# A change to a kernel

A Trainium2 kernel in raw Bass. Each change is traced through the code before it is run; then its result is given, and at the end why.

## The inputs

The reference program's inputs, by name, type and shape:

~~~text
x: float32 [2, 512, 1024]
ctx_4096: float32 [2, 1024, 1024]
g_xattn: float32 [2]
g_ffn: float32 [2]
L0_xattn_x1_scale: float32 [1]
L0_xattn_x1_zp: float32 [1]
L0_xattn_x2_scale: float32 [1]
L0_xattn_x2_zp: float32 [1]
L0_ffn_W_org: float32 [1024, 1024]
L0_ffn_lora_down: float32 [8, 1024, 64]
L0_ffn_lora_up: float32 [8, 64, 1024]
L0_ffn_lora_keys: float32 [8, 128]
L0_ffn_Wq: float32 [128, 1024]
L1_xattn_Wq: float32 [1024, 1024]
L1_xattn_Wk: float32 [1024, 256]
L1_xattn_Wv: float32 [1024, 256]
L1_xattn_Wo: float32 [1024, 1024]
L1_ffn_gate_w: float32 [1025, 3]
L1_ffn_gate_b: float32 [3]
L1_ffn_w1: float32 [3, 1024, 1024]
L1_ffn_b1: float32 [3, 1024]
L1_ffn_w2: float32 [3, 1024, 1024]
L1_ffn_b2: float32 [3, 1024]
~~~

## The kernel

This version passes the check below. Parts that the changes do not touch are left out, as marked.

~~~python
from contextlib import ExitStack
import numpy as np
import concourse.bass as bass
from concourse import mybir
F32 = mybir.dt.float32
BF16 = mybir.dt.bfloat16
I32 = mybir.dt.int32
ALU = mybir.AluOpType
ACT = mybir.ActivationFunctionType
AX = mybir.AxisListType
P = 128
B, S, D = 2, 512, 1024
SC = 1024
KT = D // P
TT = B * S // P
TB = S // P
HALF = 512
E_LORA, R_LORA, K_LORA = 8, 64, 128
ER = E_LORA * R_LORA
JT = ER // P
HEADS, KV_HEADS, HD = 32, 8, 32
REP = HEADS // KV_HEADS
KVD = KV_HEADS * HD
GROUPS = B * KV_HEADS
STEPS = REP * SC // P
EXPERTS, TOPK = 3, 2
SLOTS = B * TOPK
VISION = int(S * 0.3)
# ... lines 29 to 35 left out
SC_S1, SC_Z1, SC_S2, SC_Z2, SC_GX, SC_GF, SC_GB, SC_GL = 0, 1, 2, 3, 4, 6, 8, 11
N_SC = 14
RING_E = 4
CHUNKS = [("T", 0, k) for k in range(KT)] + [("T", 1, k) for k in range(4)]
for _k, _n in ((4, (0, 1)), (5, (2,)), (6, (3,)), (7, (4, 5))):
    CHUNKS += [("N", 0, n) for n in _n] + [("T", 1, _k)]
# ... lines 42 to 49 stand in the diff
Q_TURN = 14
Q_KEYS = 3
LEAD = 20
ROWS = REP * TB
TURN_AT = 16
ROW_LO_AT = 18
# ... lines 56 to 70 left out
def ds(i, n):
    return bass.ds(i * n, n)
def per_tile(v):
    return v[:, :].rearrange("p (k n) -> p k n", k=KT)
def xt_tile(xt, t, i):
    return per_tile(xt)[:, 4 * i:4 * i + 4, ds(t, P)]
def build(nc, x, ctx_nat, ctx_t, wts, lora_q, lora_keys, scalars, gate_w, w1, b1, w2, b2, out):
    with ExitStack() as ctx:
        def sb(name, shape, dt):
            return ctx.enter_context(nc.sbuf_tensor(name, shape, dt))
        def sem(name):
            return ctx.enter_context(nc.semaphore(name))
        X = sb("X", [P, TT * D], F32)
        XTh = sb("XTh", [P, KT * TT * P], BF16)
        XTl = sb("XTl", [P, KT * TT * P], BF16)
# ... lines 86 to 89 left out
        stage_c = [sb(f"stage_c{i}", [P, D], F32) for i in range(2)]
        xn = [sb(f"xn{i}", [P, D], F32) for i in range(2)]
        identf = sb("identf", [P, P], F32)
        identb = sb("identb", [P, P], BF16)
        onesf = sb("onesf", [P, P], F32)
        onesb = sb("onesb", [P, P], BF16)
        zero = sb("zero", [P, 1], F32)
# ... lines 97 to 100 left out
        qc = sb("qc", [P, 8], F32)
        stats = [sb(f"stats{i}", [P, 2, 6], F32) for i in range(2)]
        mv = [sb(f"mv{i}", [P, 2], F32) for i in range(2)]
        lnv = [sb(f"lnv{i}", [P, 7], F32) for i in range(2)]
        p_total = sb("p_total", [P, S], F32)
        carrier = sb("carrier", [P, 1], F32)
# ... lines 107 to 112 stand in the diff
        cvec = sb("cvec", [P, B * JT], F32)
        mxp = [sb(f"mxp{i}", [P, REP, TB, 2], F32) for i in range(2)]
        mxc = sb("mxc", [P, ROWS], F32)
        row_h = sb("row_h", [ROWS, P], BF16)
        row_l = sb("row_l", [ROWS, P], BF16)
        gwf = sb("gwf", [P, KT * EXPERTS], F32)
# ... lines 119 to 122 left out
        AM = sb("AM", [P, B, 2, TB], F32)
# ... lines 124 to 138 left out
        XQ = XTl
        XQT = R[2]
        ring = [st[:, :] for st in stage_c] + [XTh[:, :].bitcast(F32)[:, i * D:(i + 1) * D] for i in range(RING - 2)]
        kb = [[R[1][:, b * half_r + i * 2 * SC:b * half_r + (i + 1) * 2 * SC] for i in range(2)] for b in range(B)]
        junk_q = R[1][:, half_r:half_r + D]
        CB = R[1][:, 0:half_r].bitcast(F32).rearrange("p (b n) -> p b n", b=B)
        org_h, org_l = R[2], R[3]
# ... lines 146 to 152 stand in the diff
        PB = [R[5 * (i // 2)][:, :].bitcast(F32)[:, (i % 2) * REP * S:(i % 2 + 1) * REP * S] for i in range(4)]
        QS = [R[1][:, i * REP * S:(i + 1) * REP * S] for i in range(3)]
        KS = [R[1][:, 3 * REP * S + i * SC:3 * REP * S + (i + 1) * SC] for i in range(2)] + [stage_c[1][:, 0:S].bitcast(BF16)]
        VS = [stage_c[1][:, S + i * KT * HD:S + (i + 1) * KT * HD] for i in range(2)]
        PS = [R[4][:, :].bitcast(F32)[:, i * REP * S:(i + 1) * REP * S] for i in range(2)] + [stage_pair[:, :]]
        o_raw = [stage_c[0][:, i * S:(i + 1) * S] for i in range(2)]
        p_sum = p_total[:, :]
        nat_h, nat_l = (xn[1][:, :].bitcast(BF16)[:, i * D:(i + 1) * D] for i in range(2))
        rec, onat = xn[1][:, 0:S], xn[1][:, S:]
        w1_h, w1_l, w2_h, w2_l = R[0], R[1], R[2], R[3]
        hid = R[5][:, :].bitcast(F32)
        b2b = xn[0]
        junk = V[:, 0:D // 2].bitcast(BF16)
        stage_e = stage_w + stage_c
        bank = [ctx.enter_context(nc.psum_tensor(f"bank{i}", [P, HALF], F32)) for i in range(8)]
        bank_b = [b[:, :].bitcast(BF16) for b in bank]
        k_scr = nc.dram_tensor("k_scr", [B, 2, KVD, SC], BF16, kind="Internal").ap()
        q_scr = nc.dram_tensor("q_scr", [KT, B, 2, P, S], BF16, kind="Internal").ap()
# ... lines 171 to 175 left out
        lqw_in = sem("lqw_in")
# ... lines 177 to 203 left out
        cb_done = sem("cb_done")
# ... lines 205 to 207 left out
        nat_mm = sem("nat_mm")
        x_up = sem("x_up")
        nat_hi = sem("nat_hi")
        nat_lo = sem("nat_lo")
        hi_t = [sem(f"hi_t{t}") for t in range(TT)]
        lo_t = [sem(f"lo_t{t}") for t in range(TT)]
# ... lines 214 to 221 stand in the diff
        co_step = sem("co_step")
        co_exp = sem("co_exp")
        cv_done = sem("cv_done")
        h_mm = sem("h_mm")
        h_hi = sem("h_hi")
        h_lo = sem("h_lo")
# ... lines 228 to 275 left out
        def o_cols(g):
            b, kv = divmod(g, KV_HEADS)
            return slice(kv * D + b * S, kv * D + (b + 1) * S)
# ... lines 279 to 285 left out
        def _(sp):
# ... lines 287 to 299 left out
            def load_x(t):
                sp.dma_start(X[:, t * D:(t + 1) * D], x[t]).then_inc(x_in[t], 16)
# ... lines 302 to 310 left out
            sp.dma_start(keys[:, :], lora_keys).then_inc(const_in, 16)
# ... lines 312 to 340 left out
            sp.dma_start(LQW[:, :], lora_q).then_inc(lqw_in, 16)
# ... lines 342 to 344 left out
            def queries_out(b, c):
                sp.wait_ge(q_lo, KT * b + c + 1)
                for part, src in enumerate((qb_h, qb_l)):
                    sp.dma_start(q_scr[c, bass.ds(b, 1), part].rearrange("o p s -> (o p) s"),
                                 src[:, (c % 4) * S:(c % 4 + 1) * S]).then_inc(q_out[c % 4], 16)
            def keys_in(g):
                b, kv = divmod(g, KV_HEADS)
                for row, part in ((0, 0), (32, 1), (64, 0)):
                    sp.dma_start(KS[g % 3][row:row + HD, :],
                                 k_scr[b, part, ds(kv, HD), :]).then_inc(qk_in[g % 3], 16)
# ... lines 355 to 391 left out
            def load_expert(n, w, e, first, last):
                for c in range(first, last):
                    if n + c - N_WT >= RING_E:
                        sp.wait_ge(wt_done, n + c - RING_E + 1)
                    sp.dma_start(stage_e[(n + c - N_WT) % RING_E][:, :],
                                 w[bass.ds(e, 1), c].rearrange("o p n -> (o p) n")).then_inc(expert_in(n + c)[0], 16)
# ... lines 398 to 402 left out
            for s in range(SLOTS):
# ... lines 404 to 407 left out
                else:
                    sp.wait_ge(eo_done, 2 * TB * s)
                sp.dma_start(b2b[:, :], b2[bass.ds(e, 1), :].to_broadcast([P, D])).then_inc(b2_in, 16)
# ... lines 411 to 416 left out
        def _(pool):
            pool.memset(zero[:, :], 0.0).then_inc(made, 1)
            pool.memset(identf[:, :], 0.0).then_inc(made, 1)
            pool.memset(onesf[:, :], 1.0).then_inc(made, 1)
# ... lines 421 to 423 left out
            def split(n, stage, hi, lo):
                pool.wait_ge(w_in[stage], 16 * ((n - stage) // 2 + 1) if isinstance(n, int) else 8 * n - 8 * stage + 16)
                pool.tensor_tensor(hi, stage_w[stage][:, :], zero[:, :].to_broadcast([P, D]), ALU.add).then_inc(wt_hi, 1)
                pool.wait_ge(wt_hi, n + 1)
                pool.tensor_tensor(lo, stage_w[stage][:, :], hi, ALU.subtract).then_inc(wt_done, 1)
            def split_group(name, hi, lo):
                first, count = WT_AT[name], dict(WT_LAYOUT)[name]
                with pool.Fori(0, count // 2) as i:
                    for j in range(2):
                        at_col = bass.ds(i * (2 * D) + j * D, D)
                        split(first + 2 * i + j, j, hi[:, at_col], lo[:, at_col])
            for i in range(2):
                half = ds(i, HALF)
                pool.wait_ge((w_first, w_in[0])[i], 16)
                pool.tensor_tensor(kv_h[:, half], stage_w[0][:, half], zero[:, :].to_broadcast([P, HALF]),
                                   ALU.add).then_inc((kv_first, wt_hi)[i], 1)
# ... lines 440 to 443 left out
                pool.tensor_tensor(kv_l[:, half], stage_w[0][:, half], kv_h[:, half],
                                   ALU.subtract).then_inc((kv_first, wt_done)[i], 1)
            for n in range(1, 4):
                split(n, n % 2, kv_h[:, ds(n, D)], kv_l[:, ds(n, D)])
            pool.wait_ge(kv_step, B * KT)
            def add_columns(b):
                pool.wait_ge(cb_done, 2 * (b + 1))
                for t in range(b * TB, (b + 1) * TB):
                    pool.wait_ge(x_row, t + 1)
                    xt = X[:, t * D:(t + 1) * D]
                    pool.tensor_tensor(xt, xt, CB[:, b, :], ALU.add).then_inc(x_pre, 1)
            def split_down(i):
                split(WT_AT["down"] + i, i % 2, down_h[:, ds(i, D)], down_l[:, ds(i, D)])
            add_columns(0)
# ... lines 458 to 467 stand in the diff
            pool.wait_ge(x_pre, TT)
            split_group("up", up_h, up_l)
            pool.wait_ge(nat_mm, TT)
            split_group("org", org_h, org_l)
            pool.wait_ge(h_mm, B * JT)
            split_group("q", q_h, q_l)
            pool.wait_ge(nat_mm, 2 * TT)
            def stage_values(g):
# ... lines 476 to 479 left out
                pool.tensor_copy(VS[g % 2].rearrange("p (t n) -> p t n", t=KT), src[:, :, ds(kv, HD)]).then_inc(vs_done, 1)
# ... lines 481 to 488 left out
            def divided_lo(g):
                cols = o_cols(g)
                pool.wait_ge(o_hi, g + 1)
                pool.tensor_tensor(XTl[:, cols], onat, XTh[:, cols], ALU.subtract).then_inc(o_lo, 1)
            for slot in range(4):
                pool.wait_ge(q_out[slot], 16 * 2 * B * KT // 4)
            for g in range(GROUPS):
                for j in range(KT // 2):
# ... lines 497 to 503 left out
                    pool.tensor_tensor(PS[(0, 1, 2, 1)[j]], PB[2 * j % 4], PB[2 * j % 4 + 1], ALU.add).then_inc(p_add, 1)
                    if j % 2 == 1:
                        pool.wait_ge(p_add, 4 * g + j + 1)
                        pool.dma_start(PS[j - 1], PS[1], accum_op=ALU.add).then_inc(ps_sum[j // 2], 16)
# ... lines 508 to 516 left out
            for n in range(N_WT, N_WT + 2 * KT * SLOTS):
                hi, lo = ((w1_h, w1_l), (w2_h, w2_l))[(n - N_WT) // KT % 2]
                cols = ds((n - N_WT) % KT, D)
# ... lines 520 to 523 left out
                pool.tensor_tensor(lo[:, cols], stage_e[(n - N_WT) % RING_E][:, :], hi[:, cols],
                                   ALU.subtract).then_inc(wt_done, 1)
        @block.tensor
        def _(pe):
            pe.wait_ge(madeb, 2)
            def triple(outs, ah, al, bh, bl, first, last):
                for a, bs in ((ah, bh), (ah, bl), (al, bh)):
                    for o, m in zip(outs, bs):
                        mm = pe.matmul(o, a, m, start=first and a is ah and bs is bh,
                                       stop=last and a is al)
                return mm
            def kv_tile(k, first, again, begin=False):
# ... lines 536 to 539 left out
                for m in range(2):
                    if again:
                        pe.wait_ge(k_lo, 2 * (m + 1))
                    for a, r in ((kv_h, ct_h), (kv_h, ct_l), (kv_l, ct_h)):
# ... lines 544 to 551 left out
                        for h in range(2):
                            mm = pe.matmul(bank[2 * m + h][:, :], w(a, m * P, P), c(r, h * HALF, HALF),
                                           start=first and a is kv_h and r is ct_h, stop=False, skip_group_check=True)
                for t in range(KT):
                    if again and t % 2 == 0:
                        pe.wait_ge((v_act, v_dve)[t // 4], t // 2 % 2 + 1)
                    for a, r in ((ct_h, kv_h), (ct_h, kv_l), (ct_l, kv_h)):
                        mm = pe.matmul(bank[4 + t // 2][:, (t % 2) * KVD:(t % 2 + 1) * KVD], c(a, t * P, P),
                                       w(r, KVD, KVD), start=first and t % 2 == 0 and a is ct_h and r is kv_h,
                                       stop=False, skip_group_check=True)
                return mm
            def keys_values(b):
                for k in range(KT):
# ... lines 565 to 569 left out
                    mm = kv_tile(k, k == 0, b > 0 and k == 0, begin)
                    mm.then_inc(kv_step, 1)
# ... lines 572 to 575 left out
            def column_sums(b):
                for h in range(2):
                    for k in range(KT):
                        mm = pe.matmul(bank[4 + 2 * b + h][:, :], onesb[:, :],
                                       Q2[b][:, k * D + h * HALF:k * D + (h + 1) * HALF], start=k == 0, stop=k == KT - 1)
                mm.then_inc(cs_mm, 1)
            def pair(m):
                return bank[2 * (m % 2)], bank[2 * (m % 2) + 1]
            def turn_behind(n, par):
                pe.wait_ge(xn_done, TT + n + 1)
                pe.wait_ge(t_lo, 2 * n)
                for k in range(KT):
                    mm = pe.transpose(bank[4 + k // 4][:, (k % 4) * P:(k % 4 + 1) * P], xn[par][:, k * P:(k + 1) * P],
                                      identf[:, :])
                mm.then_inc(turned, 1)
            def quantised_tile(t):
                pe.wait_ge(xq_t[t], 16)
                if t >= 2:
                    pe.wait_ge(x_up, 2 * (t - 1))
                for h in range(2):
                    for k in range(KT):
                        mm = pe.matmul(pair(t)[h][:, :], XQT[:, k * D + t * P:k * D + (t + 1) * P],
# ... lines 598 to 618 stand in the diff
                    mm = triple([bank[H_BANK[u]][:, :]], down_h[:, k * ER + j * P:k * ER + (j + 1) * P],
                                down_l[:, k * ER + j * P:k * ER + (j + 1) * P],
                                [XTh[:, k * D + b * S:k * D + (b + 1) * S]], [XTl[:, k * D + b * S:k * D + (b + 1) * S]],
                                k == 0, k == KT - 1)
                mm.then_inc(h_mm, 1)
            pe.wait_ge(c_done, CHUNKS.index(("N", 0, KT - 1)) + 1)
# ... lines 625 to 627 left out
            pe.wait_ge(k_lo, 8)
            for t in range(2):
                quantised_tile(t)
            pe.wait_ge(c_done, len(CHUNKS))
            column_sums(1)
            quantised_tile(2)
# ... lines 634 to 648 stand in the diff
            lora_hidden(0)
            pe.wait_ge(x_up, 2 * (TT - 1))
# ... lines 651 to 670 stand in the diff
                pe.wait_ge(x_up, 2 * (m - 1))
                outs = [bank[2 * par][:, :], bank[2 * par + 1][:, :]]
                for k in range(KT):
                    cols = bass.ds(k * D + t * P, P)
                    mm = triple(outs, XTh[:, cols], XTl[:, cols],
                                [w_h[:, k * D + h * HALF:k * D + (h + 1) * HALF] for h in range(2)],
                                [w_l[:, k * D + h * HALF:k * D + (h + 1) * HALF] for h in range(2)],
                                k == 0, k == KT - 1 and not lora)
                if lora:
                    if isinstance(t, int) and t == 0:
                        pe.wait_ge(h_lo, B * JT)
                    for j in range(JT):
                        cols = bass.ds(j * D + t * P, P)
                        mm = triple(outs, HT_h[:, cols], HT_l[:, cols],
                                    [up_h[:, j * D + h * HALF:j * D + (h + 1) * HALF] for h in range(2)],
                                    [up_l[:, j * D + h * HALF:j * D + (h + 1) * HALF] for h in range(2)],
                                    False, j == JT - 1)
                mm.then_inc(nat_mm, 1)
# ... lines 689 to 692 left out
            def query_item(item, steps=()):
# ... lines 694 to 696 left out
                for k in range(KT):
# ... lines 698 to 702 left out
                    w, r = slice(k * D + c * P, k * D + (c + 1) * P), slice(b * S + k * D, b * S + k * D + S)
                    mm = triple([bank[Q_BANKS[item % 4]][:, :]], q_h[:, w], q_l[:, w], [XTh[:, r]], [XTl[:, r]],
                                k == 0, k == KT - 1)
                mm.then_inc(q_mm, 1)
            def first_queries():
                pe.wait_ge(wt_done, WT_AT["o"])
                rows_in_place(1, range(TB))
                for item in range(Q_EARLY):
                    query_item(item)
            pe.wait_ge(cv_done, 4)
            pe.wait_ge(h_lo, JT + 1)
            pe.wait_ge(wt_done, WT_AT["q"])
            for t in range(TT):
                token_tile(TT + t, t, t % 2, org_h, org_l, True)
            first_queries()
            pe.wait_ge(x_up, 4 * TT)
            def score_step(u):
                g, n = divmod(u, STEPS)
                h, qt, kh = n // 8, n // 2 % 4, n % 2
                if u >= 3:
                    pe.wait_ge(s_max, u - 2)
                pe.matmul(bank[s_bank(u)][:, :], QS[g % 3][0:96, h * S + qt * P:h * S + (qt + 1) * P],
# ... lines 725 to 730 left out
            def over_keys(out_bank, weights, probs, first, last):
                for h in range(REP):
                    mm = pe.matmul(out_bank[h * HD:(h + 1) * HD, :], weights, probs[:, h * S:(h + 1) * S],
                                   start=first, stop=last)
                return mm
# ... lines 736 to 743 left out
            def total(g, j):
# ... lines 745 to 747 left out
                over_keys(bank[6], onesf[:, 0:HD], PS[2 * j], j == 0, j == 1).then_inc(one_mm, 1)
            def loaded(g):
                pe.wait_ge(qk_in[g % 3], 96 * (g // 3 + 1))
            def output_part(t, k, first, last):
                outs = [bank[2 * (t % 2)][:, :], bank[2 * (t % 2) + 1][:, :]]
                cols = slice(k * D + t * P, k * D + (t + 1) * P)
                a = (XTh, XTh, XTl)
                b = (o_h, o_l, o_h)
                for n in range(first, last):
                    h, i = n % 2, n // 2
                    mm = pe.matmul(outs[h], a[i][:, cols], b[i][:, k * D + h * HALF:k * D + (h + 1) * HALF],
                                   start=k == 0 and i == 0, stop=k == KT - 1 and i == 2)
                return mm
            def output_tile(t):
                pe.wait_ge(x_up, 2 * (2 * TT + t - 1))
                for k in range(KT):
                    mm = output_part(t, k, 0, 6)
                mm.then_inc(nat_mm, 1)
            def output_step(n):
                if n == 0:
                    pe.wait_ge(wt_done, N_WT)
                    pe.wait_ge(o_lo, KV_HEADS)
                    pe.wait_ge(x_up, 2 * (2 * TT - 1))
                    pe.wait_ge(s_max, STEPS * GROUPS)
                mm = output_part(0, n // 6, n % 6, n % 6 + 1)
                if n == 6 * KT - 1:
                    mm.then_inc(nat_mm, 1)
            def group(g):
                for t in range(STEPS):
# ... lines 777 to 788 left out
                    pe.matmul(bank[t_bank(g, t)][:, :], KS[g % 3][0:98, kt * P:(kt + 1) * P],
                              QS[g % 3][0:98, h * S:(h + 1) * S], start=True, stop=True).then_inc(st_mm, 1)
# ... lines 791 to 801 left out
            for item in range(Q_EARLY, B * KT):
                if item == Q_S:
                    rows_in_place(1, range(TB, TT))
# ... lines 805 to 811 left out
            def gate_logits(b):
                rows_in_place(2, range(b * TB, (b + 1) * TB))
                pe.wait_ge(rt_read, b)
                for t in range(b * TB, (b + 1) * TB):
                    for k in range(KT):
                        cols = slice(k * D + t * P, k * D + (t + 1) * P)
                        e3 = slice(k * EXPERTS, (k + 1) * EXPERTS)
                        mm = triple([bank[6][:, t * EXPERTS:(t + 1) * EXPERTS]], XTh[:, cols], XTl[:, cols],
                                    [gwh[:, e3]], [gwl[:, e3]], k == 0, k == KT - 1)
                mm.then_inc(lg_mm, 1)
                pe.wait_ge(am_done, 4 * (b + 1))
                pe.matmul(bank[7][:, b * 2 * TB:(b + 1) * 2 * TB], onesf[:, :],
# ... lines 824 to 830 left out
            for t in range(2, TB):
                output_tile(t)
            pe.wait_ge(o_lo, GROUPS)
            for t in range(TB, TT - 2):
# ... lines 835 to 838 left out
            def hidden_tile(s, b, f):
                pe.wait_ge(act_done, KT * s + (f - 3))
                for k in range(KT):
                    if f == 0:
                        pe.wait_ge(wt_done, W1_N(s) + (k + 1))
                    cols = bass.ds(b * S + k * D, S)
                    w = slice(k * D + f * P, k * D + (f + 1) * P)
                    mm = triple([bank[f % 4][:, :]], w1_h[:, w], w1_l[:, w], [XTh[:, cols]], [XTl[:, cols]],
                                k == 0, k == KT - 1)
                mm.then_inc(a_mm, 1)
# ... lines 849 to 851 left out
            def second_layer(s):
                for i in range(TB):
                    if not isinstance(s, int) or s > 0 or i >= 2:
                        pe.wait_ge(x_fin, 2 * TB * s + (2 * i - 2))
# ... lines 856 to 858 left out
                    for halves in ((0,), (1,)) if i == TB - 1 else ((0, 1),):
                        for f in range(KT):
# ... lines 861 to 863 left out
                            cols = slice(f * S + i * P, f * S + (i + 1) * P)
                            mm = triple([outs[h] for h in halves], HT_h[:, cols], HT_l[:, cols],
# ... lines 866 to 868 left out
                        mm.then_inc(b_half if halves == (0,) else b_mm, 1)
            for k in range(KT):
                pe.wait_ge(wt_done, W1_N(0) + k + 1)
                for f in range(4):
                    if k == 0 and f % 2 == 0:
                        pe.wait_ge(x_up, 6 * TT - 2 + f)
                    w = slice(k * D + f * P, k * D + (f + 1) * P)
                    mm = triple([bank[f][:, :]], w1_h[:, w], w1_l[:, w], [XTh[:, k * D:k * D + S]],
                                [XTl[:, k * D:k * D + S]], k == 0, k == KT - 1)
                    if k == KT - 1:
                        mm.then_inc(a_mm, 1)
# ... lines 880 to 889 left out
        def _(act):
            act.dma_start(sc[:, :], scalars.to_broadcast([P, N_SC])).then_inc(sc_in, 16)
# ... lines 892 to 907 left out
            def scale_x(t):
                act.wait_ge(xn_done, t + 1)
                act.activation(xn[t % 2][:, :], xn[t % 2][:, :], ACT.Identity, bias=sc[:, SC_Z1:SC_Z1 + 1],
# ... lines 911 to 924 left out
            def add_rows(t):
                act.wait_ge(rterm_done, 1)
                act.activation(X[:, t * D:(t + 1) * D], X[:, t * D:(t + 1) * D], ACT.Identity,
# ... lines 928 to 975 left out
            for t in range(TB):
                add_rows(t)
            act.wait_ge(const_in, 48)
            def rows_turned(m, t, rooted=False, before_lower=lambda: None):
# ... lines 980 to 986 left out
                act.activation(nat_h, xn[0][:, :], ACT.Copy).then_inc(nat_hi, 1)
                act.wait_ge(nat_hi, m - TT + 1)
                act.dma_start_transpose(out=per_tile(XTh)[:, :, t * P:(t + 1) * P], in_=nat_h).then_inc(hi_t[t], 16)
                if m >= 2 * TT:
                    act.wait_ge(abs_done, t + 1)
                    act.activation(junk, xn[0][:, :], ACT.Abs, accum_out=rowabs[:, t:t + 1]).then_inc(abs_done, 1)
                before_lower()
                act.wait_ge(nat_lo, m - TT + 1)
                act.dma_start_transpose(out=per_tile(XTl)[:, :, t * P:(t + 1) * P], in_=nat_l).then_inc(lo_t[t], 16)
            def scale_rows(t):
# ... lines 997 to 1003 stand in the diff
                act.wait_ge(turned, t + 1)
                for i in range(2):
                    act.activation(xt_tile(XTh, t, i), bank[4 + i][:, :].rearrange("p (k n) -> p k n", k=4),
                                   ACT.Copy).then_inc(t_hi, 1)
            def lora_exp(b):
                act.wait_ge(co_step, 6 * b + 3)
                act.activation(coef[0:1, 1, ds(b, E_LORA)], coef[0:1, 2, ds(b, E_LORA)], ACT.Exp,
                               scale=float(K_LORA) ** -0.5 / S).then_inc(co_exp, 1)
            def hidden_out(u):
                b, j = divmod(u, JT)
                act.wait_ge(cv_done, 2 * (b + 1))
                act.wait_ge(h_mm, u + 1)
                act.activation(HT_h[:, j * D + b * S:j * D + (b + 1) * S], bank[H_BANK[u]][:, :], ACT.Copy,
                               scale=cvec[:, u:u + 1]).then_inc(h_hi, 1)
# ... lines 1018 to 1034 left out
            for u in range(JT, B * JT):
# ... lines 1036 to 1048 left out
            def divided_hi(g):
                act.wait_ge(o_mul, g + 1)
                act.activation(XTh[:, o_cols(g)], onat, ACT.Copy).then_inc(o_hi, 1)
# ... lines 1052 to 1056 left out
            def exp_group(g):
                for t in range(STEPS):
# ... lines 1059 to 1063 left out
                    act.activation(PB[kt % 4][:, h * S:(h + 1) * S], bank[t_bank(g, t)][:, :], ACT.Exp,
# ... lines 1065 to 1074 left out
            for item in range(B * KT):
# ... lines 1076 to 1080 left out
                act.activation(qb_h[:, (item % 4) * S:(item % 4 + 1) * S], bank[Q_BANKS[item % 4]][:, :],
# ... lines 1082 to 1089 left out
            def weights_hi(first, count):
                for c in range(first, first + count):
                    landed, n_landed = expert_in(N_WT + c)
                    act.wait_ge(landed, n_landed)
                    act.activation((w1_h, w2_h)[c // KT][:, ds(c % KT, D)], stage_e[c % RING_E][:, :],
# ... lines 1095 to 1105 left out
            for s in range(SLOTS):
# ... lines 1107 to 1109 left out
                for e, func in enumerate((ACT.Tanh, ACT.Gelu, ACT.Silu)):
                    with act.If_eq(reg, e):
                        for f in range(KT):
# ... lines 1113 to 1115 left out
                            act.activation(hid[:, f * S:(f + 1) * S], bank[f % 4][:, :], func,
# ... lines 1117 to 1122 left out
                if s % TOPK == TOPK - 1:
                    for t in range(b * TB, (b + 1) * TB):
                        for h in range(2):
                            half = ds(h, HALF)
                            act.wait_ge(x_fin, 2 * (TB * s + t - b * TB) + h + 1)
                            act.dma_start(out[t][:, half], X[:, t * D + h * HALF:t * D + (h + 1) * HALF]).then_inc(x_out, 16)
        @block.vector
        def _(dve):
            dve.wait_ge(made, 4)
            dve.tensor_copy(identb[:, :], identf[:, :]).then_inc(madeb, 1)
            dve.tensor_copy(onesb[:, :], onesf[:, :]).then_inc(madeb, 1)
            def chunk(n):
                kind, b, k = CHUNKS[n]
                cols = slice(k * D, (k + 1) * D)
                dve.wait_ge(c_act, n + 1)
                if kind == "T":
                    dve.tensor_tensor(ct_l[:, cols], ring[n % RING], ct_h[:, cols], ALU.subtract).then_inc(c_done, 1)
# ... lines 1140 to 1143 left out
            def statistics(n, xt, par, between=lambda: None):
# ... lines 1145 to 1154 left out
                dve.tensor_scalar(v[:, 0:1], mv[par][:, 1:2], EPS, None, ALU.add).then_inc(ln_step, 1)
            def root_inverse(n, par):
# ... lines 1157 to 1162 left out
                dve.tensor_scalar(v[:, 4:5], v[:, 3:4], -0.5, 1.5, ALU.mult, ALU.add).then_inc(ln_step, 1)
# ... lines 1164 to 1166 left out
            def apply(n, xt, par, free):
# ... lines 1168 to 1170 left out
                dve.tensor_scalar(xn[par][:, :], xt(None), mv[par][:, 0:1], v[:, 5:6], ALU.subtract,
                                  ALU.mult).then_inc(xn_done, 1)
            def clip_round(buf, dst, clip, n, done):
                dve.tensor_scalar(buf, buf, 0.0, QMAX, ALU.max, ALU.min).then_inc(clip, 1)
                dve.wait_ge(clip, n + 1)
                dve.tensor_scalar(dst, buf, MAGIC, MAGIC + MID, ALU.add, ALU.subtract).then_inc(done, 1)
            def x_tile(t):
                return lambda h: X[:, t * D:(t + 1) * D] if h is None else X[:, t * D + h * HALF:t * D + (h + 1) * HALF]
            def quantise_x(t):
                dve.wait_ge(xq_sc, t + 1)
                clip_round(xn[t % 2][:, :], XQ[:, t * D:(t + 1) * D], xq_clip, t, xq_done)
            def kv_out(b):
# ... lines 1183 to 1185 left out
                def keys_lo(i):
                    dve.wait_ge(k_hi, 4 * b + i + 1)
                    cols = slice(i * HALF, (i + 1) * HALF)
                    dve.tensor_tensor(kb[b][1][:, cols], bank[i][:, :], kb[b][0][:, cols], ALU.subtract).then_inc(k_lo, 1)
# ... lines 1190 to 1199 left out
            def constants():
# ... lines 1201 to 1205 left out
                dve.tensor_scalar(qc[:, 1:2], sc[:, SC_Z1:SC_Z1 + 1], -1.0, MID, ALU.mult, ALU.add).then_inc(qc_step, 1)
                dve.tensor_scalar(qc[:, 2:3], sc[:, SC_Z2:SC_Z2 + 1], -1.0, MID, ALU.mult, ALU.add).then_inc(qc_step, 1)
# ... lines 1208 to 1214 left out
            def gate_parts():
# ... lines 1216 to 1218 left out
                dve.tensor_tensor(gwl[:, :], gwf[:, :], gwh[:, :], ALU.subtract).then_inc(qc_step, 1)
# ... lines 1220 to 1251 left out
            dve.tensor_scalar(rterm[:, :], rowq[:, :], qc[:, 5:6], qc[:, 4:5], ALU.add, ALU.mult).then_inc(rterm_done, 1)
            chunks(29, 32)
            def column_terms(b):
                dve.wait_ge(cs_mm, b + 1)
                for h in range(2):
                    dve.tensor_scalar(CB[:, b, h * HALF:(h + 1) * HALF], bank[4 + 2 * b + h][:, :], qc[:, 3:4], None,
                                      ALU.mult).then_inc(cb_done, 1)
            def lo_parts(n, t):
                for i in range(2):
                    dve.wait_ge(t_hi, 2 * n + (i + 1))
                    dve.tensor_tensor(xt_tile(XTl, t, i), bank[4 + i][:, :].rearrange("p (k n) -> p k n", k=4),
                                      xt_tile(XTh, t, i), ALU.subtract).then_inc(t_lo, 1)
            def quantised_update(t):
                dve.wait_ge(x_pre, t + 1)
                dve.wait_ge(nat_mm, t + 1)
                for h in range(2):
                    xh = X[:, t * D + h * HALF:t * D + (h + 1) * HALF]
                    dve.scalar_tensor_tensor(out=xh, in0=bank[2 * (t % 2) + h][:, :], scalar=qc[:, 6:7], in1=xh,
                                             op0=ALU.mult, op1=ALU.add).then_inc(x_up, 1)
                dve.wait_ge(x_up, 2 * (t + 1))
                if t >= 2:
                    dve.wait_ge(xn_done, TT + t - 1)
                statistics(TT + t, x_tile(t), t % 2, lambda: lo_parts(t - 2, t - 2) if t >= 2 else None)
# ... lines 1275 to 1287 stand in the diff
                dve.tensor_scalar(c[2], s8, m, None, ALU.subtract).then_inc(co_step, 1)
                dve.wait_ge(co_exp, b + 1)
                dve.tensor_reduce(total, c[1], AX.X, ALU.add).then_inc(co_step, 1)
                dve.wait_ge(co_step, 6 * b + 4)
                dve.reciprocal(inverse, total).then_inc(co_step, 1)
                dve.wait_ge(co_step, 6 * b + 5)
                dve.tensor_scalar(c[3], c[1], inverse, None, ALU.mult).then_inc(co_step, 1)
# ... lines 1295 to 1301 stand in the diff
                cols = slice(j * D + b * S, j * D + (b + 1) * S)
                dve.wait_ge(h_hi, u + 1)
                dve.scalar_tensor_tensor(out=HT_l[:, cols], in0=bank[H_BANK[u]][:, :], scalar=cvec[:, u:u + 1],
                                         in1=HT_h[:, cols], op0=ALU.mult, op1=ALU.subtract).then_inc(h_lo, 1)
            dve.wait_ge(k_out, 32)
            column_terms(0)
            quantised_update(0)
            quantised_update(1)
            column_terms(1)
            for t in range(TT):
                dve.wait_ge(xq_t[t], 16)
# ... lines 1313 to 1325 stand in the diff
            lora_shares(1)
            gate_parts()
            for u in range(JT, B * JT):
                hidden_lo(u)
            def org_norm(t):
                m = TT + t
                dve.wait_ge(nat_mm, m + 1)
                for h in range(2):
                    xh = X[:, t * D + h * HALF:t * D + (h + 1) * HALF]
                    dve.scalar_tensor_tensor(out=xh, in0=bank[2 * (t % 2) + h][:, :], scalar=tg[:, 2:3], in1=xh,
                                             op0=ALU.mult, op1=ALU.add).then_inc(x_up, 1)
                dve.wait_ge(x_up, 2 * (m + 1))
                statistics(m + TT, x_tile(t), t % 2)
# ... lines 1339 to 1345 stand in the diff
                                  ALU.mult).then_inc(xn_done, 1)
                lower_part(t)
            def lower_part(i):
                t = i % TT
                dve.wait_ge(nat_hi, i + 1)
                if t > 0:
                    dve.wait_ge(lo_t[t - 1], 16 * (i // TT + 1))
                dve.tensor_tensor(nat_l, xn[0][:, :], nat_h, ALU.subtract).then_inc(nat_lo, 1)
            for t in range(TT):
                org_norm(t)
            def invert(g, quarter):
                cols = slice(quarter * S // 4, (quarter + 1) * S // 4)
# ... lines 1358 to 1362 left out
            def maximum(u):
# ... lines 1364 to 1368 left out
                dve.tensor_reduce(mxp[head // REP % 2][:, m, n // 2, n % 2:n % 2 + 1], bank[s_bank(u)][:, :],
                                  AX.X, ALU.max).then_inc(s_max, 1)
                if u % STEPS == STEPS - 1:
# ... lines 1372 to 1375 left out
                    dve.tensor_reduce(mxc[:, :], mxp[g % 2][:, :, :, :].rearrange("p h t k -> p (h t) k"),
                                      AX.X, ALU.max).then_inc(mx_done, 1)
            def row_lows(g):
# ... lines 1379 to 1381 left out
                dve.tensor_tensor(row_l[:, :], bank[turn_bank(g)][0:ROWS, 0:P], row_h[:, :],
                                  ALU.subtract).then_inc(row_lo, 1)
            for ks in KS:
                dve.memset(ks[96:98, :], -1.0).then_inc(minus_row, 1)
            for item in range(B * KT):
# ... lines 1387 to 1390 left out
                cols = slice((item % 4) * S, (item % 4 + 1) * S)
                dve.wait_ge(q_hi, item + 1)
                dve.tensor_tensor(qb_l[:, cols], bank[Q_BANKS[item % 4]][:, :], qb_h[:, cols], ALU.subtract).then_inc(q_lo, 1)
# ... lines 1394 to 1403 left out
            def output_norm(t):
                m = 2 * TT + t
                dve.wait_ge(nat_mm, m + 1)
                for h in range(2):
                    xh = X[:, t * D + h * HALF:t * D + (h + 1) * HALF]
                    dve.scalar_tensor_tensor(out=xh, in0=bank[2 * (t % 2) + h][:, :], scalar=tg[:, 1:2], in1=xh,
                                             op0=ALU.mult, op1=ALU.add).then_inc(x_up, 1)
                dve.wait_ge(x_up, 2 * (m + 1))
# ... lines 1412 to 1425 left out
                dve.tensor_scalar(xn[0][:, :], x_tile(t)(None), mv[t % 2][:, 0:1], v[:, 5:6], ALU.subtract,
# ... lines 1427 to 1435 left out
            def absolute_sums(b):
                tiles = slice(b * TB, (b + 1) * TB)
                dve.wait_ge(abs_done, 1 + TB * (b + 1))
                dve.memset(AM[:, b, 0, :], 0.0).then_inc(am_done, 1)
                dve.wait_ge(am_done, 4 * b + 1)
                dve.tensor_copy(AM[:, b, 0, 0:1], rowabs[:, b * TB:b * TB + 1]).then_inc(am_done, 1)
                dve.tensor_copy(AM[0:VISION - P, b, 0, 1:2], rowabs[0:VISION - P, b * TB + 1:b * TB + 2]).then_inc(am_done, 1)
                dve.wait_ge(am_done, 4 * b + 3)
                dve.tensor_tensor(AM[:, b, 1, :], rowabs[:, tiles], AM[:, b, 0, :], ALU.subtract).then_inc(am_done, 1)
            def choose_experts(b):
                tiles = slice(b * TB, (b + 1) * TB)
                dve.wait_ge(as_mm, b + 1)
                nxt(dve.tensor_reduce(AS[:, b, :], bank[7][:, b * 2 * TB:(b + 1) * 2 * TB].rearrange("p (a t) -> p a t", t=TB),
                                      AX.X, ALU.add))
                nxt(dve.tensor_scalar(rt[:, b, 0:1], AS[:, b, 0:1], 1.0 / (VISION * D), 1e-8, ALU.mult, ALU.add))
                nxt(dve.reciprocal(rt[:, b, 1:2], rt[:, b, 0:1]))
                nxt(dve.tensor_scalar(rt[:, b, 2:3], AS[:, b, 1:2], 1.0 / ((S - VISION) * D), None, ALU.mult))
                nxt(dve.tensor_tensor(rt[:, b, 3:4], rt[:, b, 2:3], rt[:, b, 1:2], ALU.mult))
                nxt(dve.scalar_tensor_tensor(out=rb[:, b, :], in0=sc[:, SC_GL:SC_GL + EXPERTS], scalar=rt[:, b, 3:4],
                                             in1=sc[:, SC_GB:SC_GB + EXPERTS], op0=ALU.mult, op1=ALU.add))
                dve.wait_ge(lg_mm, b + 1)
                nxt(dve.tensor_tensor(L[:, tiles, :],
                                      bank[6][:, b * TB * EXPERTS:(b + 1) * TB * EXPERTS].rearrange("p (t e) -> p t e", e=EXPERTS),
                                      rb[:, b:b + 1, :].to_broadcast([P, TB, EXPERTS]), ALU.add))
                f0, f1, f2 = (L[0:1, b * TB, e:e + 1] for e in range(EXPERTS))
# ... lines 1461 to 1464 left out
                nxt(dve.tensor_tensor(r[3], r[0], r[2], ALU.subtract))
                nxt(dve.tensor_scalar(r[3], r[3], 1.0, None, ALU.add))
                nxt(dve.tensor_tensor(r[4], r[1], r[2], ALU.add))
                for j in range(TOPK):
                    nxt(dve.tensor_scalar(r[5], r[3], float(j), None, ALU.is_equal))
                    nxt(dve.tensor_scalar(r[6], r[4], float(j), 2.0, ALU.is_equal, ALU.mult))
                    nxt(dve.tensor_tensor(idxf[0:1, b, j:j + 1], r[5], r[6], ALU.add))
                dve.tensor_copy(idx[0:1, b * TOPK:(b + 1) * TOPK], idxf[0:1, b, :]).then_inc(idx_done, 1)
            def over_experts(v):
                return v.rearrange("p (t o) -> p t o", o=1).to_broadcast([P, TT, EXPERTS])
            def shift_scores():
                nxt(dve.tensor_reduce(rv[:, 0, :], L[:, :, :], AX.X, ALU.max))
                dve.tensor_tensor(L[:, :, :], L[:, :, :], over_experts(rv[:, 0, :]), ALU.subtract).then_inc(rt_shifted, 1)
            def expert_shares():
                dve.wait_ge(rt_exp, 1)
                nxt(dve.tensor_reduce(rv[:, 1, :], G[:, :, :], AX.X, ALU.add))
# ... lines 1481 to 1488 left out
                nxt(dve.tensor_tensor(rv[:, 7, :], rv[:, 5, :], rv[:, 6, :], ALU.add))
                nxt(dve.tensor_scalar(rv[:, 7, :], rv[:, 7, :], 1e-8, None, ALU.add))
# ... lines 1491 to 1494 left out
            def weight_hi(n):
# ... lines 1496 to 1498 left out
                dve.tensor_copy((w1_h, w2_h)[m // KT % 2][:, ds(m % KT, D)], stage_e[m % RING_E][:, :]).then_inc(ew_hi, 1)
            for t in range(TB + 1):
# ... lines 1501 to 1503 left out
            for t in range(TB + 1, TT):
# ... lines 1505 to 1509 left out
            for s in range(SLOTS):
                b, j = divmod(s, TOPK)
                if s > 0:
                    dve.wait_ge(b_mm, TB * s)
# ... lines 1514 to 1517 left out
                for f in range(KT):
                    if s > 0 and f + ahead < KT:
                        weight_hi(W1_N(s) + KT + f + ahead)
                    cols = slice(f * S, (f + 1) * S)
# ... lines 1522 to 1524 left out
                    dve.tensor_tensor(HT_l[:, cols], hid[:, cols], HT_h[:, cols], ALU.subtract).then_inc(e_lo, 1)
# ... lines 1526 to 1528 left out
                for i in range(TB):
# ... lines 1530 to 1534 left out
                    t = b * TB + i
                    u = 2 * (TB * s + i)
                    if u > 0:
                        dve.wait_ge(x_fin, u)
                    for h in range(2):
                        hc = slice(h * HALF, (h + 1) * HALF)
                        xh = X[:, t * D + h * HALF:t * D + (h + 1) * HALF]
                        dve.scalar_tensor_tensor(out=xh, in0=b2b[:, hc], scalar=TV[:, j * TT + t:j * TT + t + 1], in1=xh,
                                                 op0=ALU.mult, op1=ALU.add).then_inc(eo_done, 1)
                    for h in range(2):
                        xh = X[:, t * D + h * HALF:t * D + (h + 1) * HALF]
                        if i == TB - 1 and h == 0:
                            dve.wait_ge(b_half, s + 1)
                        else:
                            dve.wait_ge(b_mm, TB * s + i + 1)
                        dve.wait_ge(eo_done, u + h + 1)
                        dve.scalar_tensor_tensor(out=xh, in0=bank[4 + 2 * (i % 2) + h][:, :],
                                                 scalar=TV[:, j * TT + t:j * TT + t + 1], in1=xh,
                                                 op0=ALU.mult, op1=ALU.add).then_inc(x_fin, 1)
    return nc
_SHAPES = {"x": (TT, P, D), "ctx_nat": (B, KT, P, D), "ctx_t": (B, KT, P, SC), "wts": (N_WT, P, D),
           "lora_q": (P, KT * P), "lora_keys": (P, E_LORA), "scalars": (1, N_SC), "gate_w": (P, KT * EXPERTS),
# ... lines 1557 to 1593 left out
~~~

## The check

Each version is built for the chip and then run in the instruction-level simulator with its race detector on. The run must end, and the outputs must be finite and agree with the reference within bounds. A version can fail by a data race, a semaphore race, a deadlock, NaN or inf, wrong values, a read of memory that it has not written, or a refusal by the build. The simulator fills memory that was never written with NaN and refuses most reads of bytes that still belong to an earlier tile. The race detector takes semaphore waits and drains, with what follows from them, as order. Queue order serves between TensorE's matmuls and transposes, except in the row-tile case below; on another engine it does not order a compute instruction's write after an earlier compute instruction's read, whatever the distance. It also counts as data races, when nothing orders them, two engines on one PSUM bank and 32-partition quadrant, reads included; two matmuls from different row tiles of one tiling mode into one bank and quadrant; and two Pool instructions in which different Q7 cores both read or both write the same 16 partitions, the cores being counted from each operand's start partition. A wait on an engine's compute instruction covers its earlier compute instructions. Most reads of SBUF or PSUM bytes last written under another tensor's name are refused, padding included.

## Change 1, to the kernel above

~~~diff
--- before.py
+++ after.py
@@ -42,8 +42,10 @@
 CHUNKS += [("N", *divmod(n, KT)) for n in range(6, B * KT)]
 RING = 6
 WARM = 60
-H_BANK = (7, 0, 6, 7, 1, 6, 7, 2)
-LQ_BANK = (6, 0)
+H_BANK = (7, 0, 1, 7, 0, 1, 2, 3)
+LQ_BANK = 6
+LQ_SUMS = 256
+LQ_OUT = 320
 Q_BANKS = (6, 7, 2, 3)
 Q_S = 4
 Q_EARLY = 2
@@ -107,6 +109,7 @@
         rterm = sb("rterm", [P, TT], F32)
         rowq = sb("rowq", [P, TT], F32)
         lq = sb("lq", [P, B], F32)
+        x_total = sb("x_total", [P, B * KT], F32)
         keys = sb("keys", [P, E_LORA], F32)
         coef = sb("coef", [1, 4, B * E_LORA], F32)
         coefs = sb("coefs", [1, B, 3], F32)
@@ -146,7 +149,6 @@
         up_h, up_l = R[1][:, 0:half_r], R[1][:, half_r:]
         HT_h, HT_l = R[4][:, 0:half_r], R[4][:, half_r:]
         LQW = stage_c[0]
-        lqw_h, lqw_l = (stage_c[1][:, :].bitcast(BF16)[:, i * KT * P:(i + 1) * KT * P] for i in range(2))
         q_h, q_l = R[0], R[5]
         qb_h, qb_l = R[4][:, 0:half_r], R[4][:, half_r:]
         o_h, o_l = R[2], R[3]
@@ -214,8 +216,8 @@
         turned = sem("turned")
         t_hi = sem("t_hi")
         t_lo = sem("t_lo")
-        lqw_hi = sem("lqw_hi")
-        lqw_done = sem("lqw_done")
+        sum_mm = sem("sum_mm")
+        total_done = sem("total_done")
         lq_mm = sem("lq_mm")
         sc_mm = sem("sc_mm")
         bc_mm = sem("bc_mm")
@@ -458,10 +460,6 @@
             split_down(0)
             split_down(1)
             add_columns(1)
-            pool.wait_ge(lqw_in, 16)
-            pool.tensor_tensor(lqw_h, LQW[:, :], zero[:, :].to_broadcast([P, KT * P]), ALU.add).then_inc(lqw_hi, 1)
-            pool.wait_ge(lqw_hi, 1)
-            pool.tensor_tensor(lqw_l, LQW[:, :], lqw_h, ALU.subtract).then_inc(lqw_done, 1)
             split_down(2)
             split_down(3)
             pool.wait_ge(k_out, 64)
@@ -598,21 +596,29 @@
                                        Q2[t // TB][:, k * D + h * HALF:k * D + (h + 1) * HALF],
                                        start=k == 0, stop=k == KT - 1)
                 mm.then_inc(nat_mm, 1)
+            def row_total(t):
+                b = t // TB
+                for k in range(KT):
+                    at = LQ_SUMS + b * KT + k
+                    mm = pe.matmul(bank[LQ_BANK][:, at:at + 1], xn[t % 2][:, k * P:(k + 1) * P], onesf[:, 0:1],
+                                   start=t % TB == 0, stop=t % TB == TB - 1, skip_group_check=True)
+                mm.then_inc(sum_mm, 1)
             def lora_query(b):
-                pe.wait_ge(t_lo, 2 * TB * (b + 1))
+                pe.wait_ge(lqw_in, 16)
+                pe.wait_ge(total_done, b + 1)
                 for k in range(KT):
-                    r = slice(k * D + b * S, k * D + (b + 1) * S)
-                    w = slice(k * P, (k + 1) * P)
-                    mm = triple([bank[LQ_BANK[b]][:, :]], lqw_h[:, w], lqw_l[:, w], [XTh[:, r]], [XTl[:, r]],
-                                k == 0, k == KT - 1)
+                    mm = pe.matmul(bank[LQ_BANK][:, LQ_OUT + b:LQ_OUT + b + 1], LQW[:, k * P:(k + 1) * P],
+                                   x_total[:, b * KT + k:b * KT + k + 1], start=k == 0, stop=k == KT - 1,
+                                   skip_group_check=True)
                 mm.then_inc(lq_mm, 1)
             def lora_scores(b):
                 pe.wait_ge(co_step, 6 * b + 1)
-                pe.matmul(bank[LQ_BANK[b]][0:1, 0:E_LORA], lq[:, b:b + 1], keys[:, :], start=True, stop=True).then_inc(sc_mm, 1)
+                pe.matmul(bank[LQ_BANK][0:1, 64 * b:64 * b + E_LORA], lq[:, b:b + 1], keys[:, :], start=True, stop=True,
+                          skip_group_check=True).then_inc(sc_mm, 1)
             def lora_spread(b):
                 pe.wait_ge(co_step, 6 * b + 6)
-                pe.matmul(bank[LQ_BANK[b]][:, E_LORA:2 * E_LORA], onesf[0:1, :], coef[0:1, 3, ds(b, E_LORA)],
-                          start=True, stop=True).then_inc(bc_mm, 1)
+                pe.matmul(bank[LQ_BANK][:, 64 * b + E_LORA:64 * b + 2 * E_LORA], onesf[0:1, :], coef[0:1, 3, ds(b, E_LORA)],
+                          start=True, stop=True, skip_group_check=True).then_inc(bc_mm, 1)
             def lora_hidden(u):
                 b, j = divmod(u, JT)
                 for k in range(KT):
@@ -634,15 +640,18 @@
             pe.wait_ge(cb_done, 2)
             turn_behind(0, 0)
             quantised_tile(3)
+            pe.wait_ge(cb_done, 4)
+            row_total(0)
             turn_behind(1, 1)
+            row_total(1)
             for t in range(4, TT - 1):
                 quantised_tile(t)
                 turn_behind(t - 2, t % 2)
-            pe.wait_ge(cb_done, 4)
-            pe.wait_ge(lqw_done, 1)
+                row_total(t - 2)
             lora_query(0)
             quantised_tile(TT - 1)
             turn_behind(TT - 3, 1)
+            row_total(TT - 3)
             pe.wait_ge(const_in, 48)
             lora_scores(0)
             pe.wait_ge(wt_done, WT_AT["up"])
@@ -651,20 +660,22 @@
             lora_hidden(1)
             lora_spread(0)
             turn_behind(TT - 2, 0)
+            row_total(TT - 2)
             pe.wait_ge(cv_done, 2)
             lora_hidden(2)
             turn_behind(TT - 1, 1)
+            row_total(TT - 1)
             pe.wait_ge(h_lo, 1)
             lora_hidden(3)
-            pe.wait_ge(x_up, 2 * TT)
+            lora_query(1)
             pe.wait_ge(h_lo, 2)
-            lora_query(1)
+            pe.wait_ge(t_lo, 2 * TT)
             lora_hidden(4)
             lora_scores(1)
             pe.wait_ge(h_lo, 3)
             lora_hidden(5)
             lora_spread(1)
-            pe.wait_ge(h_lo, 4)
+            pe.wait_ge(x_up, 2 * TT)
             lora_hidden(6)
             lora_hidden(7)
             def token_tile(m, t, par, w_h, w_l, lora):
@@ -997,7 +1008,7 @@
                 root(TT + t, t % 2)
                 act.wait_ge(ln_bias, t + 1)
                 if t >= 2:
-                    act.wait_ge(turned, t - 1)
+                    act.wait_ge(sum_mm, t - 1)
                 act.activation(xn[t % 2][:, :], X[:, t * D:(t + 1) * D], ACT.Identity, bias=lnv[t % 2][:, 6:7],
                                scale=lnv[t % 2][:, 5:6]).then_inc(xn_done, 1)
             def turned_out(t):
@@ -1275,13 +1286,16 @@
                 root_inverse(TT + t, t % 2)
                 v = lnv[t % 2]
                 dve.tensor_scalar(v[:, 6:7], mv[t % 2][:, 0:1], v[:, 5:6], -1.0, ALU.mult, ALU.mult).then_inc(ln_bias, 1)
+            def row_totals(b):
+                dve.wait_ge(sum_mm, TB * (b + 1))
+                dve.tensor_copy(x_total[:, ds(b, KT)], bank[LQ_BANK][:, LQ_SUMS + b * KT:LQ_SUMS + (b + 1) * KT]).then_inc(total_done, 1)
             def lora_mean(b):
                 dve.wait_ge(lq_mm, b + 1)
-                dve.tensor_reduce(lq[:, b:b + 1], bank[LQ_BANK[b]][:, :], AX.X, ALU.add).then_inc(co_step, 1)
+                dve.tensor_copy(lq[:, b:b + 1], bank[LQ_BANK][:, LQ_OUT + b:LQ_OUT + b + 1]).then_inc(co_step, 1)
             def lora_shares(b):
                 c = [coef[0:1, i, ds(b, E_LORA)] for i in range(4)]
                 m, total, inverse = (coefs[0:1, b, i:i + 1] for i in range(3))
-                s8 = bank[LQ_BANK[b]][0:1, 0:E_LORA]
+                s8 = bank[LQ_BANK][0:1, 64 * b:64 * b + E_LORA]
                 dve.wait_ge(sc_mm, b + 1)
                 dve.tensor_reduce(m, s8, AX.X, ALU.max).then_inc(co_step, 1)
                 dve.wait_ge(co_step, 6 * b + 2)
@@ -1295,7 +1309,7 @@
                 dve.wait_ge(bc_mm, b + 1)
                 for i in range(2):
                     rows = slice(i * R_LORA, (i + 1) * R_LORA)
-                    dve.tensor_copy(cvec[rows, ds(b, JT)], bank[LQ_BANK[b]][rows, E_LORA + i:2 * E_LORA:2]).then_inc(cv_done, 1)
+                    dve.tensor_copy(cvec[rows, ds(b, JT)], bank[LQ_BANK][rows, 64 * b + E_LORA + i:64 * b + 2 * E_LORA:2]).then_inc(cv_done, 1)
                 dve.wait_ge(cv_done, 2 * (b + 1))
             def hidden_lo(u):
                 b, j = divmod(u, JT)
@@ -1313,13 +1327,15 @@
             quantised_update(2)
             for t in range(3, TT - 1):
                 quantised_update(t)
+            row_totals(0)
+            quantised_update(TT - 1)
             lora_mean(0)
-            quantised_update(TT - 1)
             lora_shares(0)
             lo_parts(TT - 2, TT - 2)
             hidden_lo(0)
             hidden_lo(1)
             lo_parts(TT - 1, TT - 1)
+            row_totals(1)
             hidden_lo(2)
             hidden_lo(3)
             lora_mean(1)
@@ -1339,7 +1355,7 @@
                 v = lnv[t % 2]
                 root_inverse(m + TT, t % 2)
                 if t == 0:
-                    dve.wait_ge(turned, TT)
+                    dve.wait_ge(sum_mm, TT)
                 else:
                     dve.wait_ge(nat_lo, t)
                 dve.tensor_scalar(xn[0][:, :], x_tile(t)(None), mv[t % 2][:, 0:1], v[:, 5:6], ALU.subtract,
~~~

### Trace

1. The hunks in order.
 - Constants: `H_BANK` becomes `(7, 0, 1, 7, 0, 1, 2, 3)`. `LQ_BANK` becomes the single bank 6, with sums at columns 256 to 271 and query output at 320 to 321.
 - SBUF: `x_total` [128, 16] F32 is added; `lqw_h` and `lqw_l` go.
 - Semaphores: `sum_mm` and `total_done` replace `lqw_hi` and `lqw_done`.
 - Pool: the `lqw_in` wait and the two split instructions go.
 - PE helpers: `row_total` is new; `lora_query`, `lora_scores` and `lora_spread` all use bank 6.
 - PE order: `cb_done` 4 is waited on early, `row_total` follows each `turn_behind`, and the waits around `lora_hidden` move.
 - ACT: `scale_rows` waits `sum_mm` instead of `turned`.
 - DVE: `row_totals` is new, `lora_mean` becomes a one-column copy, the shares read bank 6, the order shifts, and `org_norm` waits `sum_mm`.

2. Space and operands. `x_total` adds 64 bytes per partition, which is small. `row_total` takes fp32 `xn` as stationary [128, 128] and `onesf[:, 0:1]` as moving, with a [128, 1] fp32 output in PSUM. `lora_query` takes `LQW` and an `x_total` column, both fp32 in SBUF. Column 271 and column 321 lie inside the 512 of a bank. These operands are legal.

3. First writers. `x_total` is written by `row_totals(b)`, which increments `total_done`; PE waits `total_done, b + 1`. `LQW` is guarded on PE by `lqw_in` 16. `onesf` is a Pool memset, and DVE waits `made` 4 before `madeb`, which PE waits on at its start. Is `xn` overwritten under `row_total`? `scale_rows(t)` waits `sum_mm, t - 1`, which covers `row_total(t - 2)`, the same buffer. `org_norm(0)` waits `sum_mm` 8. Both buffer reuses are closed.

4. Does bank 6 still hold column sums when `row_total(0)` starts? `column_sums(1)` fills banks 6 and 7, and `column_terms(1)` brings `cb_done` to 4 after reading them. PE waits `cb_done, 4` just before `row_total(0)`. That reuse is ordered.

5. Deadlock. `lora_query(0)` waits `total_done` 1. DVE reaches `row_totals(0)` after `quantised_update(6)`, which needs `nat_mm` 7 (tile 6 is already issued), `xn_done` 13 (`scale_rows(4)` needs `sum_mm` 3) and `turned` 5 for `lo_parts(4)`. PE has issued all of these before `lora_query(0)`. `quantised_update(7)` needs `xn_done` 14 (`sum_mm` 4) and `turned` 6, both available before `lora_scores(0)` waits. `row_totals(1)` needs `sum_mm` 8; PE gets there after `t_lo` 14 and `co_step` 6, both earlier on DVE. No cycle appears in the printed lines.

6. Bank 6 between PE and DVE. `row_totals(0)` does `dve.wait_ge(sum_mm, TB * (b + 1))`, which is 4, then reads bank 6 columns 256 to 263 on all partitions. On PE, the loop `for t in range(4, TT - 1)` runs t = 4, 5, 6 and issues `row_total` 2, 3, 4. The trip t = 5 brings `sum_mm` to 4. The trip t = 6 issues `quantised_tile(6)`, `turn_behind(4, 0)` and `row_total(4)`, which writes bank 6 columns 264 to 271 on all 128 partitions.

7. Does anything order `row_total(4)` after the DVE read? `quantised_tile(6)` waits `x_up` 10. `turn_behind(4)` waits `xn_done` 13 and `t_lo` 8. The value `t_lo` 8 comes from `lo_parts(3)` inside `quantised_update(5)`; `xn_done` 13 comes from `scale_rows(4)`. The read stands later on DVE, after `quantised_update(6)`. The first wait on `total_done` is in `lora_query(0)`, after `row_total(4)`. Nor does the DVE read require `row_total(4)` to be complete: its wait is for 4 and `row_total(4)` gives 5. `quantised_update(6)` reaches `turned` 5 through `lo_parts(4)`, but that transpose precedes the `row_total(4)` matmuls. The pair is unordered. The columns are disjoint, but the Trainium skill's PSUM page says a PE write and a VectorE read of one bank and quadrant collide even on disjoint columns. This is a bank conflict.

8. It recurs. `lora_mean(0)` reads bank 6 after `lq_mm` 1, while PE issues `row_total(5)` before `lora_scores(0)` waits `co_step` 1. `lora_shares(0)` reads bank 6 around `row_total(6)`; PE waits `co_step` 6 in `lora_spread(0)`, but the `cvec` copies after `bc_mm` are unordered against `row_total(6)`, since `cv_done` 2 is waited on only afterwards.

9. Bank 1 at the end. `H_BANK[5]` is now 1, read by `hidden_out(5)` and `hidden_lo(5)` (`h_lo` 6). Before `token_tile(TT, 0, 0, ...)`, which writes banks 0 and 1, PE waits `cv_done` 4, `h_lo` JT + 1 = 5, `wt_done` to q, and `x_up` 14. Does `wt_done` imply more? Pool waits `nat_mm` TT before "org" and `h_mm` 8 only before "q", so it does not. `h_lo` 5 covers bank 0 (u = 4) but not bank 1 (u = 5). Under the old table u = 4 was in bank 1, and 5 was enough. This is a second race.

10. Accumulation. `row_total(0)` sets `start` for each of eight k. The Trainium skill's PSUM page says `first_mm` clears the bits of the whole 2 KiB bank on the written quadrants, so the k = 7 start leaves columns 256 to 262 with clear bits. At t = 1, k = 0 to 6 overwrite and tile 0's sums are lost. Batch 1 loses bits in the same way, and `lora_query(0)`'s start clears them again. This damages the LoRA shares. Whether the output leaves its bounds cannot be read here.

11. The other moved waits. `lora_hidden(0)` needs `t_lo` 8, already met in `turn_behind(4)`. `lora_hidden(4)` has `t_lo` 16. u = 3 in bank 7 has `h_lo` 1, u = 4 in bank 0 has `h_lo` 2, and u = 5 in bank 1 has `h_lo` 3. u = 6 and u = 7 in banks 2 and 3 have `x_up` 16. These close.

12. Weighing. The unordered bank 6 pair of step 7 exists on every schedule and is met first; the races of steps 8 and 9 follow. The lost partial sums would show only when outputs are compared. The forecast is a data race report, a PSUM bank conflict between `row_total(4)` and `row_totals(0)`.

Verdict before the run: it fails with a data race (chance of passing: 3 in 100).

### Result

The version failed with a data race.

~~~text
PsumBankConflict: PSUM bank conflict (core 0): DVE READ(bank6) and the earlier PE WRITE(bank6) both use PSUM bank 6, partitions 0-31, and nothing orders them: the earlier instruction is PE instruction #860 and engine DVE is only synchronized with PE instructions through #852.
Prior Instruction I-2410 :  PE Matmult out=[dt.float32@bank6_set+271:[[512, 128], [1, 1]]] in=[dt.float32@onesf_set:[[128, 128], [1, 1]], dt.float32@xn0_set+896:[[1024, 128], [1, 128]]] start_tensor_calc=True stop_tensor_calc=False tile_size=(128, 128) tile_position=(0, 0)  update:S[sum_mm]++1
Current Instruction I-11452 : DVE TensorCopy wait:S[sum_mm]>=4 out=[dt.float32@x_total_set:[[16, 128], [1, 8]]] in=[dt.float32@bank6_set+256:[[512, 128], [1, 8]]]  update:S[total_done]++1
~~~

## Trying a fix

Step 7. DVE TensorCopy waits `sum_mm` 4 and knows PE through #852; #860 wrote column 271, in `row_total(4)`. PE must wait `total_done` 1 first. Steps 8 to 10 name the like slips: waits on `co_step` 1, `cv_done` 2, `h_lo` 6; one `start` for bank 6.

~~~diff
--- before.py
+++ after.py
@@ -599,8 +599,10 @@
             def row_total(t):
                 b = t // TB
+                if t == TB:
+                    pe.wait_ge(total_done, 1)
                 for k in range(KT):
                     at = LQ_SUMS + b * KT + k
                     mm = pe.matmul(bank[LQ_BANK][:, at:at + 1], xn[t % 2][:, k * P:(k + 1) * P], onesf[:, 0:1],
-                                   start=t % TB == 0, stop=t % TB == TB - 1, skip_group_check=True)
+                                   start=t == 0 and k == 0, stop=t % TB == TB - 1, skip_group_check=True)
                 mm.then_inc(sum_mm, 1)
             def lora_query(b):
@@ -609,15 +611,15 @@
                 for k in range(KT):
                     mm = pe.matmul(bank[LQ_BANK][:, LQ_OUT + b:LQ_OUT + b + 1], LQW[:, k * P:(k + 1) * P],
-                                   x_total[:, b * KT + k:b * KT + k + 1], start=k == 0, stop=k == KT - 1,
+                                   x_total[:, b * KT + k:b * KT + k + 1], start=False, stop=k == KT - 1,
                                    skip_group_check=True)
                 mm.then_inc(lq_mm, 1)
             def lora_scores(b):
                 pe.wait_ge(co_step, 6 * b + 1)
-                pe.matmul(bank[LQ_BANK][0:1, 64 * b:64 * b + E_LORA], lq[:, b:b + 1], keys[:, :], start=True, stop=True,
+                pe.matmul(bank[LQ_BANK][0:1, 64 * b:64 * b + E_LORA], lq[:, b:b + 1], keys[:, :], start=False, stop=True,
                           skip_group_check=True).then_inc(sc_mm, 1)
             def lora_spread(b):
                 pe.wait_ge(co_step, 6 * b + 6)
                 pe.matmul(bank[LQ_BANK][:, 64 * b + E_LORA:64 * b + 2 * E_LORA], onesf[0:1, :], coef[0:1, 3, ds(b, E_LORA)],
-                          start=True, stop=True, skip_group_check=True).then_inc(bc_mm, 1)
+                          start=False, stop=True, skip_group_check=True).then_inc(bc_mm, 1)
             def lora_hidden(u):
                 b, j = divmod(u, JT)
@@ -652,4 +654,5 @@
             quantised_tile(TT - 1)
             turn_behind(TT - 3, 1)
+            pe.wait_ge(co_step, 1)
             row_total(TT - 3)
             pe.wait_ge(const_in, 48)
@@ -661,6 +664,6 @@
             lora_spread(0)
             turn_behind(TT - 2, 0)
+            pe.wait_ge(cv_done, 2)
             row_total(TT - 2)
-            pe.wait_ge(cv_done, 2)
             lora_hidden(2)
             turn_behind(TT - 1, 1)
@@ -722,5 +725,5 @@
                     query_item(item)
             pe.wait_ge(cv_done, 4)
-            pe.wait_ge(h_lo, JT + 1)
+            pe.wait_ge(h_lo, JT + 2)
             pe.wait_ge(wt_done, WT_AT["q"])
             for t in range(TT):
~~~

Each bank 6 write now follows the DVE reads before it, and bank 1 is read before the token tile. One `start` clears bank 6; every later result has its own columns, so first writes overwrite and sums survive. The new waits could deadlock, but DVE reaches each read on transposes and sums already issued: `scale_rows` calls `root` before waiting `sum_mm`. Left-out ACT order and a start-less group are the remaining risks, moderate ones. Chance of passing: 82 in 100.

The patched version passed the check.

The pass confirms the ordered bank 6 accesses; it was not run on a chip. The waits, the single `start` and `h_lo` 6 were not tested alone. The patch cures the fault and keeps the change. Its cost is added order: `row_total(4)` waits behind `quantised_update(6)`, `row_total(5)` behind `quantised_update(7)`. `row_totals(0)` could stand just after `quantised_update(5)`, but PE would still need its wait for `total_done` 1: the `t_lo` 8 that it awaits in `turn_behind(4)` comes from inside `quantised_update(5)`, before that place.

## Why change 1 failed

The deciding rule is in the message and on the Trainium skill's PSUM page: two engines on one bank and quadrant must be ordered, disjoint columns included. Before the change, each next PE write to bank 6 waited for DVE's reads: `lora_scores(0)` on `co_step` 1, `lora_hidden(2)` on `cv_done` 2.

A chip would be harmed if the accesses overlap. The page measures `PSUM_COLLISION`, status 1004 and wrong read data, and says hardware does not stall.

The trace in hindsight. The forecast was right. Steps 6 and 7 decided it, and they hold.

Other faults, none of them shown by a run of its own:
- Step 8's pairs stand in the failing code. The patched version keeps one bank and parts them in time, with `co_step` 1 before `row_total(5)` and `cv_done` 2 before `row_total(6)`.
- Step 9's race on bank 1 follows from `H_BANK[5]` = 1 with `h_lo` awaited only to 5. The patched version waits `JT + 2`, which is 6.
- Step 10's lost sums follow from start being set for every k of tiles 0 and 4, and from the starts of the query, the scores and the spread of batch 0 while batch 1's sums are open. The patched version sets it only at `t == 0 and k == 0`, and drops it from the query, the scores and the spread, which share the bank with open sums.

The failing run settles only the first pair. The effect of step 10 on the outputs stays open.

To carry over. When several small PSUM results are packed into one bank, check each access by VectorE or ScalarE against the TensorE writes before and after it that share the bank and a 32-partition quadrant, even in other columns, and find what orders each pair, one way or the other. Check too that a start flag there does not clear the bits of sums still open.
